# A change to a kernel

A Trainium2 kernel in raw Bass. Each change is traced through the code before it is run; then its result is given, and at the end why.

## The kernel

This version passes the check below. Parts that the changes do not touch are left out, as marked.

~~~python
import concourse.bass as bass
from concourse import mybir
from contextlib import ExitStack
def gnn_ffn_kernel(nc, x, src, dst, W1_l, b1, W1_r, W2_l, b2, W2_r, wr, br, F1, fb1, F2, fb2, out):
    fp32, f32r = mybir.dt.float32, mybir.dt.float32r
    i32, u32 = mybir.dt.int32, mybir.dt.uint32
    ALU, ACT, AX = mybir.AluOpType, mybir.ActivationFunctionType, mybir.AxisListType
    ds = bass.ds
    N, D = x.shape
    E = dst.shape[0]
    H = F1.shape[1]
    P = 128
    KD, KH = D // P, H // P
    R, TN = 125, 4
    GN = R * TN
    NG = N // GN
    NE, TE, EC = 100, 5, P
    NT = N // NE
    NC = N // R
    EPS = 1e-5
# ... lines 21 to 28 stand in the diff
    rec = nc.dram_tensor("edge_records", [2 * E + 2 * EC, 4], fp32).ap()
    h_dram = nc.dram_tensor("hidden", [N, D], fp32).ap()
# ... lines 31 to 36 stand in the diff
        def sb(name, shape, dt=fp32):
            return ctx.enter_context(nc.sbuf_tensor("sb_" + name, shape, dt))
        def sems(prefix, names):
            return {n: ctx.enter_context(nc.semaphore(prefix + n)) for n in names.split()}
        ident, ones = sb("ident", [P, P]), sb("ones", [P, P])
        ones_r = sb("ones_r", [2, P], f32r)
        iota_n, tile_base = sb("iota_n", [P, GN]), sb("tile_base", [P, NT])
        tri = sb("tri", [R, R])
        col_rank = sb("col_rank", [R, NC])
        lane = sb("lane", [R, 2])
# ... lines 47 to 50 left out
        w_hi = {n: sb(n + "_hi", [P, KD, D], f32r) for n in convs}
        w_lo = {n: sb(n + "_lo", [P, KD, D], f32r) for n in convs}
# ... lines 53 to 64 left out
        X, XN = sb("X", [P, 2, TN, D]), sb("XN", [P, 2, TN, D])
        G, GB = sb("G", [P, 2, TE, D]), sb("GB", [P, 2, TE, D])
        O = sb("O", [R, 2, TN, D])
        S = sb("S", [P, 2, TE, NE])
        idx = sb("idx", [P, 2, TE], u32)
# ... lines 70 to 73 left out
        U = sb("U", [P, 4 * 2 * KD * GN], f32r)
        part = 2 * KD * GN
        XTH, XTL, ATH, ATL = (U[:, n * part:(n + 1) * part].rearrange("p (s k n) -> p s k n", s=2, k=KD)
                              for n in range(4))
        HTH, HTL = (U[:, n * KH * GN:(n + 1) * KH * GN].rearrange("p (h n) -> p h n", h=KH) for n in range(2))
        CTH, CTL = sb("CTH", [P, KD, GN], f32r), sb("CTL", [P, KD, GN], f32r)
        GL = sb("GL", [P, 2, GN])
        BG, X2, YO = X[0:R], XN[0:R], G[0:R, :, 0:TN, :]
# ... lines 82 to 93 stand in the diff
        blk_last_i, blk_last = sb("blk_last_i", [1, R], i32), sb("blk_last", [1, R])
        near_i, near = sb("near_i", [R, 2], i32), sb("near", [R, 2])
        thr, blk_f, blk_cnt, lo_f = (sb(n, [R, TN]) for n in ("thr", "blk_f", "blk_cnt", "lo_f"))
        blk_u, lo_i = sb("blk_u", [R, TN], u32), sb("lo_i", [R, TN], i32)
        CH_MAX = -(-E // EC)
# ... lines 99 to 101 left out
        fix_start, fix_chunks, fix_before = (sb(n, [1, NG], i32) for n in ("fix_start", "fix_chunks", "fix_before"))
        fix_list, fix_num = sb("fix_list", [1, NG], i32), sb("fix_num", [1, 1], i32)
        place, place_col = sb("place", [1, NG]), sb("place_col", [NG, 1])
        fix_rec = sb("fix_rec", [EC, 4])
        fix_sums = stage[:, 0:(KD + 1) * GN].rearrange("p (d n) -> p d n", d=KD + 1)
        WIDE = NC + 1
        def wides(t, n, dt=fp32):
            flat = t[0:R].rearrange("p s k d -> p (s k d)")
# ... lines 110 to 124 stand in the diff
        def rows_of(t, g):
            return t.rearrange("(g k p) d -> g p k d", k=TN, p=R)[ds(g, 1)].rearrange("g p k d -> (g p) k d")
        def operand(e, n):
            own = (n < KD) == (e is b)
            return own, n % KD, n % KD + (0 if own else KD)
        dst_blk, src_blk = (t.rearrange("(p j) -> p j", p=R) for t in (dst, src))
        dst_i, src_i = wx[0].bitcast(i32), wx[1].bitcast(i32)
        flat = "p k n -> p (k n)"
        weights = [(w, KD, stage[:, n * KD * D:(n + 1) * KD * D], w_hi[c], w_lo[c])
                   for n, (c, w) in enumerate(zip(convs, (W1_l, W1_r, W2_l, W2_r)))]
        weights += [(F1, KD, stage[:, :], f1_hi, f1_lo), (F2, KH, stage[:, :], f2_hi, f2_lo)]
        @block.sync
        def _(sp):
            sp.dma_start(dst_i, dst_blk).then_inc(q["dst_in"], 16)
            sp.dma_start(src_i, src_blk).then_inc(q["src_in"], 16)
            sp.wait_ge(q["near_set"], 1)
            sp.dma_start(near_i[1:R, 0:1], dst_blk[0:R - 1, EB - 1:EB]).then_inc(q["near_in"], 16)
# ... lines 142 to 161 stand in the diff
                if not first:
                    sp.wait_ge(a["xn"], g - 1)
                sp.dma_start(X[0:R, s], rows_of(x, g)).then_inc(a[f"x{s}"], 16)
            def load_records(g, s4):
                _, starts = nc.values_load_multi_w_load_instructions(lo_row[0:1, ds(TE * g, TE)], engines=[mybir.EngineType.SP],
                                                                     min_val=0, max_val=E)
                for j, start in enumerate(starts):
                    sp.dma_start(edge_tab[:, ds(TE * g + j, 1), :].rearrange("p a w -> p (a w)"),
                                 rec[ds(start, EC), :]).then_inc(a[f"rec{s4}"], 16)
# ... lines 171 to 193 left out
            def repair(f, second):
                sp.wait_ge(q["fix_ok"], 1)
                num = sp.value_load(fix_num[0:1, 0:1], min_val=0, max_val=NG)
                with sp.If(num > 0):
                    with sp.Fori(0, num) as k:
# ... lines 199 to 202 left out
                        sp.dma_start(X[0:R, 0], rows_of(x, g)).then_inc(f["rows"], 16)
                        sp.dma_start(XN[0:R, 0], rows_of(h_dram if second else x, g)).then_inc(f["rows"], 16)
                        with sp.Fori(0, chunks) as j:
                            sp.wait_ge(f["free"], before + j + 1)
                            sp.dma_start(fix_rec[:, :], rec[ds(start + EC * j, EC), :]).then_inc(f["rec"], 16)
# ... lines 208 to 210 left out
                        sp.sem_inc(f["landed"], 1)
                sp.sem_inc(f["done"], 1)
# ... lines 213 to 217 left out
            def load_xb(g, s, first):
# ... lines 219 to 221 left out
                sp.dma_start(X[0:R, s], rows_of(x, g)).then_inc(b[f"x{s}"], 16)
# ... lines 223 to 240 left out
                if g - 1 < NG:
                    load_xb(g - 1, (g - 1) % 2, False)
            for s in range(2):
                sp.wait_ge(b[f"st{s}"], 16 * (NG // 2))
            repair(fb, True)
# ... lines 246 to 251 stand in the diff
            def wait_apart(done, count):
                pool.wait_ge(done, count)
                gp.tensor_tensor(pool_scrap[:, :], ones[0:1, 0:1], ones[0:1, 0:1], ALU.mult)
            def iota(t, pattern, base, mult):
                return gp.iota(t, pattern, base=base, channel_multiplier=mult, allow_small_or_imprecise_dtypes=True)
            gp.memset(ident[:, :], 0.0)
            gp.memset(tri[:, :], 1.0).then_inc(q["pool_step"], 1)
            pool.wait_ge(q["pool_step"], 1)
            gp.affine_select(out=ident[:, :], in_=ident[:, :], compare_op=ALU.not_equal, fill=1.0, base=0,
# ... lines 261 to 269 left out
            iota(lane[:, 1:2], [[0, 1]], NC, NC).then_inc(q["pool_const"], 1)
            for n, t in enumerate((b1, b2, fb2)):
                gp.dma_start(bias_in[:, n, :], t.rearrange("(a d) -> a d", a=1).broadcast_to([2, D])).then_inc(q["bias_ld"], 16)
            gp.dma_start(fb1_col[:, :], fb1.rearrange("(h p) -> p h", p=P)).then_inc(q["bias_ld"], 16)
            gp.dma_start(wr_row[:, :], wr.rearrange("d a -> a d").broadcast_to([R, D])).then_inc(q["bias_ld"], 16)
            gp.dma_start(br_col[:, :], br.rearrange("(a d) -> a d", a=1).broadcast_to([R, 1])).then_inc(q["bias_ld"], 16)
            pool.wait_ge(q["blk_idx"], 1)
            for k in range(TN):
                gp.indirect_dma_start(out=wg[k].bitcast(i32), out_offset=None, in_=dst_blk,
                                      in_offset=bass.IndirectOffsetOnAxis(ap=blk_u[:, k:k + 1], axis=0),
                                      bounds_check=R - 1, oob_is_err=False).then_inc(q["row_in"], 16)
            def fetch(out_t, table, offsets, done):
                for j in range(offsets.shape[1]):
                    gp.indirect_dma_start(out=out_t[:, j], out_offset=None, in_=table,
                                          in_offset=bass.IndirectOffsetOnAxis(ap=offsets[:, j:j + 1], axis=0),
                                          bounds_check=N - 1, oob_is_err=False).then_inc(done, 16)
            def edge_sources(g, s, done):
                gp.tensor_copy(idx[:, s, :], edge_tab[:, ds(TE * g, TE), 0].bitcast(i32)).then_inc(done, 1)
                wait_apart(done, g + 1)
# ... lines 289 to 300 left out
            def repair(f, second):
                pool.wait_ge(q["fix_ok"], 1)
                num = pool.value_load(fix_num[0:1, 0:1], min_val=0, max_val=NG)
                with pool.If(num > 0):
                    with pool.Fori(0, num) as k:
# ... lines 306 to 308 left out
                        with pool.Fori(0, chunks) as j:
                            pool.wait_ge(f["rec"], 16 * (before + j) + 16)
                            pool.sem_inc(q["waited"], 1)
                            gp.tensor_copy(idx[:, 0, 0:1], fix_rec[:, 0:1].bitcast(i32)).then_inc(f["idx"], 1)
                            pool.wait_ge(f["idx"], before + j + 1)
                            pool.sem_inc(q["waited"], 1)
                            fetch((GB if second else G)[:, 0], h_dram if second else x, idx[:, 0, 0:1], q["fix_ga"])
                            pool.wait_ge(q["fix_ga"], 16)
                            gp.inc_swdge_sem([q["fix_ga"]], [16], mode="sub")
                            pool.sem_inc(f["in"], 1)
                pool.wait_ge(f["done"], 1)
# ... lines 320 to 322 left out
            def gather_h(g, s, first):
                if not first:
                    pool.wait_ge(b["A"], 2 * g - 2)
                edge_sources(g, s, b["idx"])
                fetch(GB[:, s], h_dram, idx[:, s], b[f"ga{s}"])
            for g in range(4):
                gather_h(g, g % 2, g < 2)
            with pool.Fori(2, NG // 2) as i:
# ... lines 331 to 338 stand in the diff
                gp.tensor_copy(iq[:, s, :], q_tab[:, ds(TN * n, TN)]).then_inc(c["idx"], 1)
                wait_apart(c["idx"], n + 1)
                fetch(SG[:, s], stat_dram, iq[:, s], c[f"g{s}"])
                fetch(BG[:, s], out, ig[:, s], c[f"g{s}"])
            def store_selected(done, s):
                pool.wait_ge(c["y"], 2 * done)
                gp.tensor_copy(isc[:, s, :], n_tab[:, ds(TN * done - TN, TN)]).then_inc(c["sidx"], 1)
                wait_apart(c["sidx"], done)
                for k in range(TN):
# ... lines 348 to 364 stand in the diff
                pool.wait_ge(c[f"sc{s}"], 16 * TN * octs)
        @block.vector
        def _(dve):
            v = nc.vector
            taken = {}
            def after(ins, on):
                taken[on.name] = taken.get(on.name, 0) + 1
                ins.then_inc(on, 1)
                dve.wait_ge(on, taken[on.name])
            def weight_low(n):
                _, _, at, hi, lo = weights[n]
                dve.wait_ge(q["w_hi"], n + 1)
                after(v.tensor_tensor(lo[:, :, :].rearrange(flat), at, hi[:, :, :].rearrange(flat).bitcast(fp32),
                                      ALU.subtract), q["w_lo"])
            st = q["dve_step"]
            v.memset(edge_tab[:, 0, :], 0.0)
            v.memset(MV[:, :, :, :], 0.0)
            v.memset(SG[:, :, :, :], 0.0)
            v.memset(eps_col[:, :], EPS)
            v.memset(pad_rec[:, :], 0.0)
# ... lines 385 to 390 stand in the diff
            dve.wait_ge(q["dst_in"], 16)
            v.tensor_copy(dst_f, dst_i)
            dve.wait_ge(q["near_in"], 48)
            v.tensor_copy(blk_last[:, :], blk_last_i[:, :]).then_inc(q["blk_last_ok"], 1)
            after(v.tensor_copy(near[:, :], near_i[:, :]), st)
            v.tensor_tensor(goes_on[:, 1:EB], dst_f[:, 1:EB], dst_f[:, 0:EB - 1], ALU.is_equal)
            v.tensor_tensor(goes_on[:, 0:1], dst_f[:, 0:1], near[:, 0:1], ALU.is_equal)
            after(v.tensor_tensor(goes_on[:, EB:EB + 1], dst_f[:, EB - 1:EB], near[:, 1:2], ALU.is_equal), st)
# ... lines 399 to 407 left out
            after(v.tensor_copy(run_end[:, 2:3], to_end[:, 0:1]), q["ends"])
            dve.wait_ge(q["pool_const"], 1)
            dve.wait_ge(q["blk_all"], 1)
            for k in range(TN):
                v.tensor_scalar(wgb[k][:, 0:R], banks[0][0:R, 0:R], thr[:, k:k + 1], 0.0, ALU.is_lt, ALU.add,
                                accum_out=blk_f[:, k:k + 1])
            after(v.memset(carry_row[:, :, :], 0.0), st)
            after(v.tensor_copy(blk_u[:, :], blk_f[:, :]), q["blk_idx"])
            weight_low(0)
            dve.wait_ge(q["ends_in"], 16)
# ... lines 418 to 421 left out
            after(v.tensor_copy(carry_row[:, 1, 0:R - 1], scan_row[:, 1, 1:R]), q["carries"])
            dve.wait_ge(q["bias_ld"], 16 * 6)
# ... lines 424 to 431 left out
            dve.wait_ge(q["carry_ld"], 16)
# ... lines 433 to 438 left out
            dve.wait_ge(q["src_in"], 16)
            after(v.tensor_copy(stat[:, :, 0].bitcast(i32), src_i), q["rec_done"])
            dve.wait_ge(q["row_in"], 16 * TN)
            for k in range(TN):
                v.tensor_scalar(wgb[k], wg[k].bitcast(i32), thr[:, k:k + 1], 0.0, ALU.is_lt, ALU.add,
                                accum_out=blk_cnt[:, k:k + 1])
            after(v.tensor_copy(lane_cnt[:, :], ones[0:R, 0:1]), st)
            after(v.scalar_tensor_tensor(lo_f[:, :], blk_f[:, :], float(EB), blk_cnt[:, :], ALU.mult, ALU.add), st)
            after(v.tensor_copy(lo_i[:, :], lo_f[:, :]), q["lo_done"])
            weight_low(len(convs))
            dve.wait_ge(q["lo_in"], 16)
            flag, first, number, chunk_f, listed, until, key = (t[:, :] for t in grp)
# ... lines 451 to 470 left out
            after(v.tensor_tensor(place[:, :], key, flag, ALU.mult), q["place"])
            v.tensor_tensor(number, until, listed, ALU.subtract)
            dve.wait_ge(q["listed"], 1)
            after(v.tensor_copy(place_col[:, :], banks[1][0:NG, 0:1]), st)
            after(v.tensor_scalar(place_at, iota_n[0:NG, 1:NG + 1], place_col[:, 0:1], None, ALU.is_equal), q["place"])
            v.tensor_copy(fix_before[:, :], number)
            v.tensor_copy(fix_num[:, :], fix_sum[:, :])
            dve.wait_ge(q["listed"], 2)
            after(v.tensor_scalar(fix_list[:, :], banks[2][0:1, 0:NG], float(-N), 0.0, ALU.add, ALU.max), st)
            dve.sem_inc(q["fix_ok"], 1)
            for f in (fa, fb):
                dve.sem_inc(f["free"], 1)
            weight_low(len(convs) + 1)
            def low_parts(g, s, e, blocks):
                for n in blocks:
                    own, d, bank = operand(e, n)
                    hi, lo = (XTH, XTL) if own else (ATH, ATL)
                    dve.wait_ge(e["hi"], 2 * KD * g + n + 1)
                    v.tensor_tensor(lo[:, s, d, :], banks[bank][:, 0:GN], hi[:, s, d, :].bitcast(fp32),
                                    ALU.subtract).then_inc(e["lo"], 1)
            def edge_ends(g, s, e, first):
                if not first:
                    dve.wait_ge(e["A"], KD * (g - 1))
                v.scalar_tensor_tensor(S[:, s], iota_n[:, :].rearrange("p (j n) -> p j n", j=TE), tile_base[:, ds(TE * g, 1)],
                                       edge_tab[:, ds(TE * g, TE), 1:2].broadcast_to([P, TE, NE]),
                                       ALU.add, ALU.is_equal).then_inc(e["S"], 1)
            def stats_a(g, s, turn):
# ... lines 498 to 506 left out
                for k in range(TN + TE):
                    rows = R if k < TN else P
# ... lines 509 to 538 left out
            def counted(on, base, per):
                n = [0]
                def step_(ins):
# ... lines 542 to 545 left out
                    dve.sem_inc(q["waited"], 1)
                return step_, n
            def repair(f, second):
                CHUNK_STEPS, ROW_STEPS = (4 if second else 7), (21 if second else 13)
                dve.wait_ge(q["fix_ok"], 1)
                num = dve.value_load(fix_num[0:1, 0:1], min_val=0, max_val=NG)
                with dve.If(num > 0):
                    with dve.Fori(0, num) as k:
# ... lines 554 to 558 left out
                        with dve.Fori(0, chunks) as j:
                            chunk, n = counted(f["step"], CHUNK_STEPS * (before + j), CHUNK_STEPS)
                            dve.wait_ge(f["in"], before + j + 1)
                            dve.sem_inc(q["waited"], 1)
# ... lines 563 to 570 left out
                            v.tensor_scalar(S[:, 0].rearrange("p k n -> p (k n)"), iota_n[:, :], edge_at[:, 0, 0:1], None,
                                            ALU.is_equal).then_inc(f["op"], 1)
# ... lines 573 to 575 left out
                            dve.sem_inc(f["free"], 1)
# ... lines 577 to 583 left out
                        dve.wait_ge(f["rows"], 32 * k + 32)
                        dve.sem_inc(q["waited"], 1)
# ... lines 586 to 594 left out
                        if not second:
# ... lines 596 to 599 left out
                            last.then_inc(f["row_in"], 1)
                        else:
                            dve.sem_inc(f["row_in"], 1)
# ... lines 603 to 608 left out
                        last.then_inc(f["lo"], 1)
                        dve.wait_ge(f["D"], k + 1)
                        for m in range(TN // 2):
                            rows = (X[0:R, 0] if second else O[:, 0])[:, 2 * m:2 * m + 2, :].rearrange("p k d -> p (k d)")
# ... lines 613 to 629 left out
            def x1_b(g, s, turn):
                dve.wait_ge(b["D"], g + 1)
                dve.wait_ge(b[f"x{s}"], 16 * (turn + 1))
                for m in range(TN // 2):
                    rows = X[0:R, s, 2 * m:2 * m + 2, :].rearrange("p k d -> p (k d)")
# ... lines 635 to 658 left out
            def router_b(g, s):
# ... lines 660 to 671 left out
                v.tensor_scalar(stat[:, ds(TN * g, TN), 2], wdot[:, s, :], br_col[:, 0:1], None, ALU.add).then_inc(b["tab"], 1)
# ... lines 673 to 682 left out
            dve.wait_ge(fa["done"], 1)
# ... lines 684 to 694 left out
            dve.wait_ge(b["base"], NG)
            repair(fb, True)
            dve.wait_ge(fb["done"], 1)
            dve.wait_ge(b["tab"], NG)
            cs = c["step"]
# ... lines 700 to 705 stand in the diff
            after(v.tensor_scalar(half_i, bits, 16, None, ALU.logical_shift_right), cs)
            after(v.tensor_copy(hi, half_i), cs)
            after(v.tensor_scalar(half_i, bits, 2 ** HALF_BITS - 1, None, ALU.bitwise_and), cs)
            after(v.tensor_copy(lo, half_i), cs)
            after(v.tensor_scalar(scrap, stat[:, :, 1], 1.0, None, ALU.add), cs)
            after(v.reciprocal(rank, scrap), cs)
            v.memset(stat[:, :, 3], 0.0)
            after(v.tensor_tensor(stat[:, :, 1], stat[:, :, 1], rank, ALU.mult), c["stat_done"])
            def search(data, level):
# ... lines 715 to 717 left out
                with dve.Fori(0, DIGITS // 2) as i:
                    for m in range(2):
                        n = 2 * i + (DIGITS * level + m)
                        for j in range(3):
                            last = v.tensor_scalar(wg[3 + j], data, trial[:, j:j + 1], 0.0, ALU.is_ge, ALU.add,
                                                   accum_out=lane_cnt3[:, j:j + 1])
                        last.then_inc(c["counted"], 1)
                        v.tensor_scalar(steps[1 - m][:, :], steps[m][:, :], 0.25, None, ALU.mult)
                        dve.wait_ge(c["total"], n + 1)
                        v.tensor_scalar(reach[:, :], banks[0][0:R, 0:3], float(KSEL), 0.0, ALU.is_ge, ALU.add,
                                        accum_out=digit[:, :]).then_inc(c["cand"], 1)
                        dve.wait_ge(c["cand"], 3 * n + 1)
                        v.scalar_tensor_tensor(found[:, :], digit[:, :], steps[m][:, 0:1], found[:, :], ALU.mult,
                                               ALU.add).then_inc(c["cand"], 1)
                        dve.wait_ge(c["cand"], 3 * n + 2)
                        v.tensor_scalar(trial[:, :], steps[1 - m][:, :], found[:, 0:1], None, ALU.add).then_inc(c["cand"], 1)
                        dve.wait_ge(c["cand"], 3 * n + 3)
            search(hi, 0)
            v.tensor_scalar(above, hi, found[:, 0:1], None, ALU.is_gt)
            after(v.tensor_scalar(equal, hi, found[:, 0:1], None, ALU.is_equal), cs)
            after(v.scalar_tensor_tensor(rank, lo, 1.0, equal, ALU.add, ALU.mult), cs)
            after(v.scalar_tensor_tensor(upto, above, float(2 ** (HALF_BITS + 1)), rank, ALU.mult, ALU.add), cs)
# ... lines 740 to 747 stand in the diff
            after(v.tensor_copy(rank, banks[1][0:R, 0:NC]), cs)
            after(v.tensor_tensor_scan(upto, scrap, col_sum, 0.0, ALU.mult, ALU.add), cs)
# ... lines 750 to 763 stand in the diff
                v.tensor_scalar(m8far[:, :], m8[:, :], 0.0, FAR, ALU.is_equal, ALU.mult)
                v.match_replace(key, m8[:, :], key, 0.0).then_inc(c["max8"], 1)
                dve.wait_ge(c["max8"], 2 * m + 2)
                v.tensor_scalar(n_tab[:, ds(OCT * m, OCT)], m8[:, :], float(-R), lane[:, 0:1], ALU.mult, ALU.add)
# ... lines 768 to 773 stand in the diff
                    dve.wait_ge(c["T"], KD * (n - 1))
                for k in range(TN):
                    last = v.tensor_scalar(X2[:, s, k, :], BG[:, s, k, :], SG[:, s, k, 0:1], SG[:, s, k, 1:2],
                                           ALU.subtract, ALU.mult)
                last.then_inc(c["x2"], 1)
            def low_c(n):
                for d in range(KD):
                    dve.wait_ge(c["hiT"], KD * n + d + 1)
                    v.tensor_tensor(CTL[:, d, :], banks[d][:, 0:GN], CTH[:, d, :].bitcast(fp32), ALU.subtract).then_inc(c["loT"], 1)
            def hidden_c(n, first):
                for h in range(KH):
# ... lines 785 to 789 left out
                    v.tensor_tensor(HTL[:, h, :], GL[:, h % 2, :], HTH[:, h, :].bitcast(fp32), ALU.subtract).then_inc(c["hlo"], 1)
            def result_c(n, s, turn, first, m):
# ... lines 792 to 794 left out
                for k in (2 * m, 2 * m + 1):
                    last = v.scalar_tensor_tensor(YO[:, s, k, :], banks[6 + m][0:R, (k % 2) * D:(k % 2) * D + D],
                                                  SG[:, s, k, 2:3], BG[:, s, k, :], ALU.mult, ALU.add)
                last.then_inc(c["y"], 1)
            def turn_c(n, s, turn, first):
                hidden_c(n, first and s == 0)
                norm_c(n + 1, 1 - s, turn + s, first and s == 0)
                result_c(n, s, turn, first, 0)
# ... lines 803 to 815 stand in the diff
        def _(act):
            s_ = nc.scalar
            def high_parts(g, s, e, first, blocks):
                for n in blocks:
                    own, d, bank = operand(e, n)
# ... lines 821 to 823 left out
                    s_.activation((XTH if own else ATH)[:, s, d, :], banks[bank][:, 0:GN], ACT.Copy).then_inc(e["hi"], 1)
# ... lines 825 to 850 left out
            def load_weight(n):
                w, k, at, _, _ = weights[n]
                if n >= len(convs):
                    act.wait_ge(q["w_lo"], n)
                act.dma_start(at.rearrange("p (k n) -> p k n", k=k), w.rearrange("(k p) n -> p k n", p=P)).then_inc(q["w_ld"], 16)
            for n in range(len(convs)):
                load_weight(n)
            for n, (_, _, at, hi, _) in enumerate(weights):
                if n >= len(convs):
                    load_weight(n)
                    act.wait_ge(q["w_ld"], 16 * (n + 1))
                else:
                    act.wait_ge(q["w_ld"], 16 * len(convs))
                s_.activation(hi[:, :, :].rearrange(flat), at, ACT.Copy).then_inc(q["w_hi"], 1)
# ... lines 865 to 887 left out
            def repair(f, second):
                act.wait_ge(q["fix_ok"], 1)
# ... lines 890 to 902 left out
                act.wait_ge(f["done"], 1)
# ... lines 904 to 928 left out
            with act.Fori(2, NG // 2 - 1) as i:
                turn_b(2 * i, 0, i, 4)
                turn_b(2 * i + 1, 1, i, 4)
            turn_b(NG - 2, 0, NG // 2 - 1, 4)
            turn_b(NG - 1, 1, NG // 2 - 1, 4, True)
            for s in range(2):
# ... lines 935 to 941 stand in the diff
                    if not first and d == 0:
                        act.wait_ge(c["h1"], KH * n)
                    s_.activation(CTH[:, d, :], banks[d][:, 0:GN], ACT.Copy).then_inc(c["hiT"], 1)
            def turn_c(n, first):
                for h in range(KH):
                    act.wait_ge(c["h1"], KH * n + h + 1)
                    if not first or h >= 2:
                        act.wait_ge(c["hlo"], KH * n + h - 1)
                    s_.activation(GL[:, h % 2, :], banks[2 + h % 4][:, 0:GN], ACT.Gelu_apprx_tanh,
                                  bias=fb1_col[:, h:h + 1]).then_inc(c["gelu"], 1)
                high_c(n + 1, False)
# ... lines 953 to 959 left out
        def _(pe):
            t = nc.tensor
            pe.wait_ge(q["blk_last_ok"], 1)
            pe.wait_ge(q["pool_const"], 1)
            t.matmul(banks[0][0:R, 0:R], ones[0:1, 0:R], blk_last[:, :], start=True, stop=True).then_inc(q["blk_all"], 1)
            pe.wait_ge(q["place"], 1)
            t.matmul(banks[1][0:NG, 0:1], place[:, :], ones[0:1, 0:1], start=True, stop=True).then_inc(q["listed"], 1)
            pe.wait_ge(q["place"], 2)
            t.matmul(banks[2][0:1, 0:NG], lane[0:NG, 0:1], place_at, start=True, stop=True).then_inc(q["listed"], 1)
            pe.wait_ge(q["w_lo"], len(convs))
# ... lines 970 to 973 left out
            def transposes(rows, done):
                for d in range(KD):
                    for k in range(TN):
                        last = t.transpose(banks[d][:, R * k:R * k + R], rows[0:R, k, P * d:P * d + P], ident[0:R, 0:R])
                    last.then_inc(done, 1)
            def neighbours(edges, s, done):
                for d in range(KD):
# ... lines 981 to 983 left out
                    last.then_inc(done, 1)
            def dense(s, bias, wl, wr_, done):
                for k in range(TN):
                    o = banks[4 + 2 * s + k // 2][0:R, (k % 2) * D:(k % 2) * D + D]
                    t.matmul(o, ones_r[:, 0:R], bias_r[:, bias, :], start=True, stop=False)
                    for d in range(KD):
                        at = slice(R * k, R * k + R)
                        three(o, XTH[:, s, d, at], XTL[:, s, d, at], w_hi[wr_][:, d, :], w_lo[wr_][:, d, :], False)
                        last = three(o, ATH[:, s, d, at], ATL[:, s, d, at], w_hi[wl][:, d, :], w_lo[wl][:, d, :], d == KD - 1)
                last.then_inc(done, 1)
            def inputs_a(g, s, first):
                pe.wait_ge(a["gn"], g + 1)
                pe.wait_ge(a["S"], g + 1)
                if not first:
                    pe.wait_ge(a["lo"], 2 * KD * g - KD)
                neighbours(GB[:, s], s, a["A"])
                pe.wait_ge(a["xn"], g + 1)
                if not first:
                    pe.wait_ge(a["lo"], 2 * KD * g)
                transposes(XN[:, s], a["T"])
            def outputs_a(g, s, first):
                pe.wait_ge(a["lo"], 2 * KD * (g + 1))
# ... lines 1006 to 1019 left out
            def inputs_b(g, s, turn, first):
                pe.wait_ge(b[f"h{s}"], 16 * (turn + 1))
                if not first:
                    pe.wait_ge(b["lo"], 2 * KD * g - KD)
# ... lines 1024 to 1026 left out
                if not first:
                    pe.wait_ge(b["lo"], 2 * KD * g)
                neighbours(GB[:, s], s, b["A"])
            def outputs_b(g, s, first):
                pe.wait_ge(b["lo"], 2 * KD * (g + 1))
# ... lines 1032 to 1034 left out
            def repair(f, second):
                pe.wait_ge(q["fix_ok"], 1)
                num = pe.value_load(fix_num[0:1, 0:1], min_val=0, max_val=NG)
                with pe.If(num > 0):
                    with pe.Fori(0, num) as k:
# ... lines 1040 to 1042 left out
                        with pe.Fori(0, chunks) as j:
                            pe.wait_ge(f["op"], before + j + 1)
                            for d in range(KD + 1):
                                rows = GB[:, 0, 0, P * d:P * d + P] if d < KD else ones[:, :]
# ... lines 1047 to 1049 left out
                        pe.wait_ge(f["row_in"], k + 1)
                        transposes(XN[:, 0], f["T"])
                        pe.wait_ge(f["lo"], k + 1)
                        dense(0, int(second), "w2l" if second else "w1l", "w2r" if second else "w1r", f["D"])
                pe.wait_ge(f["done"], 1)
# ... lines 1055 to 1066 left out
            outputs_b(NG - 1, 1, False)
            pe.wait_ge(b["x1s"], NG)
            repair(fb, True)
            for level in range(2):
                with pe.Fori(0, DIGITS) as i:
# ... lines 1072 to 1086 stand in the diff
                    pe.wait_ge(c["loT"], KD * n)
                transposes(X2[:, s], c["T"])
            def turn_c(n, s, first):
                pe.wait_ge(c["loT"], KD * (n + 1))
                for h in range(KH):
                    if not first or h >= 4:
                        pe.wait_ge(c["gelu"], KH * n + h - 3)
                    o = banks[2 + h % 4][:, 0:GN]
                    for d in range(KD):
                        at = slice(P * h, P * h + P)
                        t.matmul(o, f1_hi[:, d, at], CTH[:, d, :], start=(d == 0), stop=False)
                        t.matmul(o, f1_hi[:, d, at], CTL[:, d, :], start=False, stop=False)
                        last = t.matmul(o, f1_lo[:, d, at], CTH[:, d, :], start=False, stop=(d == KD - 1))
                    last.then_inc(c["h1"], 1)
                for k in range(TN):
                    if k == TN - 1:
                        rows_c(n + 1, 1 - s, False)
                    if not first and k % 2 == 0:
                        pe.wait_ge(c["y"], 2 * n - 1 + k // 2)
                    o = banks[6 + k // 2][0:R, (k % 2) * D:(k % 2) * D + D]
                    t.matmul(o, ones_r[:, 0:R], bias_r[:, 2, :], start=True, stop=False)
                    for h in range(KH):
                        if k == 0:
                            pe.wait_ge(c["hlo"], KH * n + h + 1)
                        at = slice(R * k, R * k + R)
                        last = three(o, HTH[:, h, at], HTL[:, h, at], f2_hi[:, h, :], f2_lo[:, h, :], h == KH - 1)
                    if k % 2:
                        last.then_inc(c["m2a" if k == 1 else "m2b"], 1)
# ... lines 1115 to 1137 left out
~~~

## The check

Each version is built for the chip and then run in the instruction-level simulator with its race detector on. The run must end, and the outputs must be finite and agree with the reference within bounds. A version can fail by a data race, a semaphore race, a deadlock, NaN or inf, wrong values, a read of memory that it has not written, or a refusal by the build. The simulator fills memory that was never written with NaN and refuses most reads of bytes that still belong to an earlier tile.

## Change 1, to the kernel above

~~~diff
--- before.py
+++ after.py
@@ -21,8 +21,12 @@
     KSEL = N // 2 - 1
     EB = E // R
     OCT = 8
-    OCT_MAX = NC // OCT
-    OCT_MIN = -(-KSEL // (R * OCT))
+    MAIN_OCTS = -(-KSEL // (R * OCT))
+    MAIN = MAIN_OCTS * OCT
+    REST_OCTS = -(-(KSEL // NC + 1) * (NC - MAIN) // (R * OCT))
+    OVER_OCTS = 4
+    OVER = OVER_OCTS * OCT
+    OVER_MAX = -(-(NC - MAIN) // OVER)
     FAR = 1.0e6
     HALF_BITS = 16
     DIGITS = HALF_BITS // 2
@@ -31,6 +35,7 @@
     ends_dram = nc.dram_tensor("run_ends", [5, R], fp32).ap()
     carry_dram = nc.dram_tensor("run_carries", [2, R], fp32).ap()
     lo_dram = nc.dram_tensor("tile_starts", [NT], i32).ap()
+    rest_dram = nc.dram_tensor("rest_rows", [(REST_OCTS + 1) * OCT * R, 2], i32).ap()
     stat_dram = nc.dram_tensor("row_stats", [N, 4], fp32).ap()
     ctx = ExitStack()
     with ctx:
@@ -82,12 +87,15 @@
         SG = sb("SG", [R, 2, TN, 4])
         ig, iq, isc = (sb(n, [R, 2, TN], u32) for n in ("ig", "iq", "isc"))
         m8, m8far = sb("m8", [R, OCT]), sb("m8far", [R, OCT])
-        n_tab, q_tab = sb("n_tab", [R, (OCT_MAX + 1) * OCT], u32), sb("q_tab", [R, (OCT_MAX + 1) * OCT], u32)
+        n_tab, q_tab = (sb(n, [R, (MAIN_OCTS + REST_OCTS + 1) * OCT], u32) for n in ("n_tab", "q_tab"))
+        over_rows, over_at = sb("over_rows", [R, OVER, 2], u32), sb("over_at", [R, OVER], u32)
+        over_cnt, over_first = sb("over_cnt", [R, 1]), sb("over_first", [R, 1])
         found, digit, lane_cnt, need = (sb(n, [R, 1]) for n in ("found", "digit", "lane_cnt", "need"))
         trial, reach, lane_cnt3 = (sb(n, [R, 3]) for n in ("trial", "reach", "lane_cnt3"))
         steps = [sb(f"steps{n}", [R, 3]) for n in range(2)]
-        lane_max = sb("lane_max", [1, 1])
-        oct_f, oct_i, oct_n = sb("oct_f", [1, 1]), sb("oct_i", [1, 1], i32), sb("oct_n", [1, 1], i32)
+        lane_max, oct_f, over_f = (sb(n, [1, 1]) for n in ("lane_max", "oct_f", "over_f"))
+        rest_f, steps_f = sb("rest_f", [1, REST_OCTS]), sb("steps_f", [1, OVER_MAX])
+        oct_n, over_n = sb("oct_n", [1, 1], i32), sb("over_n", [1, 1], i32)
         run_end = sb("run_end", [R, 5])
         run_row, carry_row, scan_row = sb("run_row", [1, 5, R]), sb("carry_row", [1, 2, R]), sb("scan_row", [1, 2, R])
         carry_in = sb("carry_in", [R, 2])
@@ -110,15 +118,16 @@
             return [flat[:, i * WIDE:i * WIDE + NC] for i in range(n)]
         wx, wxn, wg, wgb = wides(X, 5), wides(XN, 5), wides(G, 6), wides(GB, 6)
         place_at = GB[0:NG].rearrange("p s k d -> p (s k d)")[:, 0:NG]
+        no_row = wgb[5].bitcast(i32)
         goes_on = XN[0:R].rearrange("p s k d -> p (s k d)")[:, 0:WIDE]
         banks = [ctx.enter_context(nc.psum_tensor(f"ps_{i}", [P, 512], fp32)) for i in range(8)]
-        q = sems("q_", "dst_in src_in near_in pool_step pool_const bias_ld w_ld w_hi w_lo ends ends_out ends_in carries "
-                       "fix_ok fix_ga place listed carries_out carry_ld blk_last_ok blk_all blk_idx row_in lo_done lo_out lo_in rec_done rec_out dve_step near_set waited")
+        q = sems("q_", "dst_in src_in near_in pool_step pool_const bias_ld w_ld w_hi w_lo ends dram_out ends_in carries "
+                       "rest_set rest_out fix_ok fix_ga place listed carry_ld blk_last_ok blk_all blk_idx row_in lo_done lo_in rec_done rec_out dve_step near_set waited")
         a = sems("a_", "x0 x1 rec0 rec1 rec2 rec3 st0 st1 ga0 ga1 idx stats aggr sqrt rstd nmr nme xn gn S T A D hi lo h")
         fix_names = "done free rec idx in step aggr sqrt op sums rows row_step row_aggr row_sqrt row_in T lo D res st landed"
         fa, fb = sems("fa_", fix_names), sems("fb_", fix_names)
         b = sems("b_", "h0 h1 x0 x1 ga0 ga1 st0 st1 idx S Sw T A D hi lo x1s stats aggr sqrt rstd nmr dot prod tab base")
-        c = sems("c_", "step counted total cand tie_in tie_sums lanes all_max octs stat_done stat_out max8 tab8 idx sidx g0 g1 sc0 sc1 "
+        c = sems("c_", "step counted total cand octs over8 over rest_in stat_done stat_out max8 tab8 idx sidx g0 g1 sc0 sc1 "
                        "x2 T hiT loT h1 gelu hhi hlo m2a m2b y")
         ctx.enter_context(nc.allow_non_contiguous_dma(reason="a few columns of the set-up"))
         block = ctx.enter_context(nc.Block())
@@ -142,20 +151,24 @@
             sp.dma_start(near_i[0:R - 1, 1:2], dst_blk[1:R, 0:1]).then_inc(q["near_in"], 16)
             sp.dma_start(blk_last_i[:, :], dst_blk[:, EB - 1:EB].rearrange("p a -> a p")).then_inc(q["near_in"], 16)
             sp.wait_ge(q["ends"], 1)
-            sp.dma_start(ends_dram.rearrange("c p -> p c"), run_end[:, :]).then_inc(q["ends_out"], 16)
-            sp.wait_ge(q["ends_out"], 16)
+            sp.dma_start(ends_dram.rearrange("c p -> p c"), run_end[:, :]).then_inc(q["dram_out"], 16)
+            sp.wait_ge(q["dram_out"], 16)
             sp.dma_start(run_row[:, :, :], ends_dram[None, :, :]).then_inc(q["ends_in"], 16)
             sp.wait_ge(q["carries"], 1)
-            sp.dma_start(carry_dram[None, :, :], carry_row[:, :, :]).then_inc(q["carries_out"], 16)
-            sp.wait_ge(q["carries_out"], 16)
+            sp.dma_start(carry_dram[None, :, :], carry_row[:, :, :]).then_inc(q["dram_out"], 16)
+            sp.wait_ge(q["dram_out"], 32)
             sp.dma_start(carry_in[:, :], carry_dram.rearrange("c p -> p c")).then_inc(q["carry_ld"], 16)
             sp.wait_ge(q["rec_done"], 1)
             sp.dma_start(rec[0:E, :].rearrange("(p j) w -> p j w", p=R), stat[:, :, :]).then_inc(q["rec_out"], 16)
             sp.dma_start(rec[E:E + EC, :], pad_rec[:, :]).then_inc(q["rec_out"], 16)
+            sp.wait_ge(q["rest_set"], 1)
+            sp.dma_start(rest_dram.rearrange("(p a) w -> p (a w)", p=R),
+                         no_row[:, 0:2 * (REST_OCTS + 1) * OCT]).then_inc(q["rest_out"], 16)
             sp.wait_ge(q["lo_done"], 1)
-            sp.dma_start(lo_dram.rearrange("(p k) -> p k", k=TN), lo_i[:, :]).then_inc(q["lo_out"], 16)
-            sp.wait_ge(q["lo_out"], 16)
+            sp.dma_start(lo_dram.rearrange("(p k) -> p k", k=TN), lo_i[:, :]).then_inc(q["dram_out"], 16)
+            sp.wait_ge(q["dram_out"], 48)
             sp.dma_start(lo_row[:, :], lo_dram[None, :]).then_inc(q["lo_in"], 16)
+            sp.wait_ge(q["rest_out"], 16)
             sp.wait_ge(q["rec_out"], 32)
             sp.wait_ge(q["lo_in"], 16)
             def load_x(g, s, first):
@@ -246,6 +259,15 @@
             sp.wait_ge(c["stat_done"], 1)
             sp.dma_start(stat_dram.rearrange("(p c) w -> p c w", p=R), stat[:, :, :]).then_inc(c["stat_out"], 16)
             sp.wait_ge(c["stat_out"], 16)
+            sp.wait_ge(c["octs"], 1)
+            octs = sp.value_load(oct_n[0:1, 0:1], min_val=MAIN_OCTS + 1, max_val=MAIN_OCTS + REST_OCTS)
+            overs = sp.value_load(over_n[0:1, 0:1], min_val=1, max_val=OVER_MAX)
+            sp.wait_ge(c["over"], 16 * OVER * overs)
+            sp.sem_inc(q["waited"], 1)
+            with sp.Fori(MAIN_OCTS, octs + 1) as m:
+                for w, tab in enumerate((n_tab, q_tab)):
+                    rows = rest_dram.rearrange("(m c p) w -> m p c w", c=OCT, p=R)[ds(m - MAIN_OCTS, 1), :, :, w]
+                    sp.dma_start(tab[:, ds(OCT * m, OCT)], rows.rearrange("m p c -> (m p) c").bitcast(u32)).then_inc(c["rest_in"], 16)
         @block.gpsimd
         def _(pool):
             gp = nc.gpsimd
@@ -331,8 +353,8 @@
                 for s in range(2):
                     gather_h(2 * i + s, s, False)
             repair(fb, True)
-            def fetch_selected(n, s, octs_made, first):
-                pool.wait_ge(c["tab8"], octs_made)
+            def fetch_selected(n, s, octs_made, first, rest=False):
+                pool.wait_ge(c["rest_in" if rest else "tab8"], 32 * octs_made if rest else octs_made)
                 if not first:
                     pool.wait_ge(c["y"], 2 * n - 2)
                 gp.tensor_copy(ig[:, s, :], n_tab[:, ds(TN * n, TN)])
@@ -348,17 +370,38 @@
                     gp.indirect_dma_start(out=out, out_offset=bass.IndirectOffsetOnAxis(ap=isc[:, s, k:k + 1], axis=0),
                                           in_=YO[:, s, k, :], in_offset=None,
                                           bounds_check=N - 1, oob_is_err=False).then_inc(c[f"sc{s}"], 16)
+            def list_over(step, first):
+                if not first:
+                    pool.wait_ge(c["over8"], 3 * OVER_OCTS * (step + 1))
+                    pool.sem_inc(q["waited"], 1)
+                for m in range(OVER_OCTS):
+                    if first:
+                        pool.wait_ge(c["over8"], 3 * m + 3)
+                    for k in range(OCT * m, OCT * m + OCT):
+                        gp.indirect_dma_start(out=rest_dram, out_offset=bass.IndirectOffsetOnAxis(ap=over_at[:, k:k + 1], axis=0),
+                                              in_=over_rows[:, k, :], in_offset=None,
+                                              bounds_check=(REST_OCTS + 1) * OCT * R - 1, oob_is_err=False).then_inc(c["over"], 16)
             pool.wait_ge(c["stat_out"], 16)
-            pool.wait_ge(c["octs"], 1)
-            octs = pool.value_load(oct_n[0:1, 0:1], min_val=OCT_MIN, max_val=OCT_MAX)
             fetch_selected(0, 0, 1, True)
             fetch_selected(1, 1, 1, True)
+            pool.wait_ge(q["rest_out"], 16)
+            list_over(0, True)
+            pool.wait_ge(c["octs"], 1)
+            octs = pool.value_load(oct_n[0:1, 0:1], min_val=MAIN_OCTS + 1, max_val=MAIN_OCTS + REST_OCTS)
+            overs = pool.value_load(over_n[0:1, 0:1], min_val=1, max_val=OVER_MAX)
+            with pool.Fori(1, overs) as i:
+                list_over(i, False)
             fetch_selected(2, 0, 2, False)
             store_selected(1, 0)
-            with pool.Fori(1, octs) as i:
+            with pool.Fori(1, MAIN_OCTS - 1) as i:
                 fetch_selected(2 * i + 1, 1, i + 1, False)
                 store_selected(2 * i, 1)
                 fetch_selected(2 * i + 2, 0, i + 2, False)
+                store_selected(2 * i + 1, 0)
+            with pool.Fori(MAIN_OCTS - 1, octs) as i:
+                fetch_selected(2 * i + 1, 1, MAIN_OCTS, False)
+                store_selected(2 * i, 1)
+                fetch_selected(2 * i + 2, 0, i + (2 - MAIN_OCTS), False, True)
                 store_selected(2 * i + 1, 0)
             store_selected(2 * octs, 1)
             for s in range(2):
@@ -385,6 +428,7 @@
             v.memset(wxn[1], 1.0)
             for k in range(TN):
                 v.memset(wg[k].bitcast(i32), N)
+            after(v.memset(no_row, N), q["rest_set"])
             after(v.memset(near_i[:, :], -1), q["near_set"])
             v.memset(pad_rec[:, 1:2], -FAR)
             dst_f, one, from_start, to_end, deg = wx[2], wxn[1], wxn[2], wxn[3], wxn[4]
@@ -700,6 +744,7 @@
             hi, lo, above, equal, flip, bits = wxn[0], wxn[1], wxn[2], wxn[3], wxn[4].bitcast(i32), wgb[0].bitcast(i32)
             half_i, strict, ties, scrap, key, rank = wgb[1].bitcast(i32), wgb[2], wgb[3], wgb[4], wgb[5], wg[0]
             col_sum, upto = wg[1], wg[2]
+            place_in_lane, all_keys, over_key = wgb[1], wgb[4], wg[5]
             w_bits = stat[:, :, 2].bitcast(i32)
             after(v.tensor_scalar(flip, w_bits, 31, -2 ** 31, ALU.arith_shift_right, ALU.bitwise_or), cs)
             after(v.tensor_tensor(bits, flip, w_bits, ALU.bitwise_xor), cs)
@@ -740,8 +785,8 @@
             after(v.tensor_scalar(lo, upto, -1.0, None, ALU.add), cs)
             search(lo, 1)
             v.tensor_scalar(ties, lo, found[:, 0:1], None, ALU.is_equal)
-            v.tensor_scalar(strict, lo, found[:, 0:1], 0.0, ALU.is_gt, ALU.add, accum_out=lane_cnt[:, :]).then_inc(c["tie_in"], 1)
-            dve.wait_ge(c["tie_sums"], 1)
+            v.tensor_scalar(strict, lo, found[:, 0:1], 0.0, ALU.is_gt, ALU.add, accum_out=lane_cnt[:, :]).then_inc(c["counted"], 1)
+            dve.wait_ge(c["total"], 2 * DIGITS + 1)
             v.tensor_copy(col_sum, banks[2][0:R, 0:NC])
             after(v.tensor_scalar(need[:, :], banks[0][0:R, 0:1], -1.0, float(KSEL), ALU.mult, ALU.add), cs)
             v.memset(scrap, 1.0)
@@ -750,14 +795,13 @@
             after(v.tensor_tensor(upto, upto, col_sum, ALU.subtract), cs)
             after(v.tensor_tensor(rank, upto, rank, ALU.add), cs)
             after(v.scalar_tensor_tensor(scrap, rank, need[:, 0:1], ties, ALU.is_lt, ALU.mult), cs)
-            after(v.scalar_tensor_tensor(rank, strict, 1.0, scrap, ALU.mult, ALU.add, accum_out=lane_cnt[:, :]), c["lanes"])
-            v.tensor_tensor(key, rank, col_rank[:, :], ALU.mult)
-            dve.wait_ge(c["all_max"], 1)
-            after(v.tensor_reduce(lane_max[:, :], banks[3][0:1, 0:R], AX.X, ALU.max), cs)
-            after(v.tensor_scalar(oct_f[:, :], lane_max[:, :], float(OCT - 1), None, ALU.add), cs)
-            after(v.tensor_copy(oct_i[:, :], oct_f[:, :]), cs)
-            after(v.tensor_scalar(oct_n[:, :], oct_i[:, :], 3, None, ALU.logical_shift_right), c["octs"])
-            octs = dve.value_load(oct_n[0:1, 0:1], min_val=OCT_MIN, max_val=OCT_MAX)
+            v.memset(upto, 1.0)
+            after(v.tensor_tensor(rank, strict, scrap, ALU.add), cs)
+            after(v.tensor_tensor_scan(place_in_lane, upto, rank, 0.0, ALU.mult, ALU.add), cs)
+            v.tensor_scalar(over_cnt[:, :], place_in_lane[:, NC - 1:NC], float(-MAIN), 0.0, ALU.add, ALU.max).then_inc(c["counted"], 1)
+            after(v.tensor_tensor(all_keys, rank, col_rank[:, :], ALU.mult), cs)
+            after(v.scalar_tensor_tensor(key, place_in_lane, MAIN + 0.5, all_keys, ALU.is_lt, ALU.mult), cs)
+            after(v.tensor_tensor(over_key, all_keys, key, ALU.subtract), cs)
             def next_eight(m):
                 v.max(m8[:, :], key).then_inc(c["max8"], 1)
                 dve.wait_ge(c["max8"], 2 * m + 1)
@@ -768,6 +812,21 @@
                 v.scalar_tensor_tensor(q_tab[:, ds(OCT * m, OCT)], m8far[:, :], lane[:, 1:2], m8[:, :], ALU.add,
                                        ALU.subtract).then_inc(c["tab8"], 1)
                 dve.wait_ge(c["tab8"], m + 1)
+            def next_over(step):
+                for m in range(OVER_OCTS):
+                    at, done = slice(OCT * m, OCT * m + OCT), 3 * (OVER_OCTS * step + m)
+                    v.max(m8[:, :], over_key).then_inc(c["over8"], 1)
+                    dve.wait_ge(c["over8"], done + 1)
+                    v.tensor_scalar(m8far[:, :], m8[:, :], 0.0, FAR, ALU.is_equal, ALU.mult)
+                    v.match_replace(over_key, m8[:, :], over_key, 0.0).then_inc(c["over8"], 1)
+                    dve.wait_ge(c["over8"], done + 2)
+                    v.tensor_scalar(over_rows[:, at, 0], m8[:, :], float(-R), lane[:, 0:1], ALU.mult, ALU.add)
+                    v.scalar_tensor_tensor(over_rows[:, at, 1], m8far[:, :], lane[:, 1:2], m8[:, :], ALU.add, ALU.subtract)
+                    last = v.scalar_tensor_tensor(over_at[:, at], iota_n[0:R, at], over_first[:, 0:1], m8far[:, :], ALU.add, ALU.add)
+                    last.then_inc(c["over8"], 1)
+                    dve.wait_ge(c["over8"], done + 3)
+                    dve.sem_inc(q["waited"], 1)
+                v.tensor_scalar(over_first[:, :], over_first[:, :], float(OVER), None, ALU.add)
             def norm_c(n, s, turn, first):
                 dve.wait_ge(c[f"g{s}"], 2 * 16 * TN * (turn + 1))
                 if not first:
@@ -803,13 +862,33 @@
                 low_c(n + 1)
                 result_c(n, s, turn, first, 1)
             next_eight(0)
+            dve.wait_ge(c["total"], 2 * DIGITS + 2)
+            v.tensor_reduce(lane_max[:, :], banks[7][0:1, 0:R], AX.X, ALU.max)
+            v.tensor_copy(over_first[:, :], banks[7][0:R, P:P + 1])
+            after(v.tensor_copy(oct_f[:, :], banks[7][0:1, P + 1:P + 2]), cs)
+            v.tensor_scalar(rest_f[:, :], tile_base[0:1, 0:REST_OCTS * (R * OCT // NE):R * OCT // NE], oct_f[:, 0:1], 0.0,
+                            ALU.is_lt, ALU.add, accum_out=need[0:1, :])
+            after(v.tensor_scalar(steps_f[:, :], iota_n[0:1, 0:OVER * OVER_MAX:OVER], lane_max[:, 0:1], 0.0,
+                                  ALU.is_lt, ALU.add, accum_out=over_f[:, :]), cs)
+            v.tensor_scalar(over_n[:, :], over_f[:, :], 1.0, None, ALU.max)
+            after(v.tensor_scalar(oct_n[:, :], need[0:1, :], 1.0, float(MAIN_OCTS), ALU.max, ALU.add), c["octs"])
+            octs = dve.value_load(oct_n[0:1, 0:1], min_val=MAIN_OCTS + 1, max_val=MAIN_OCTS + REST_OCTS)
+            overs = dve.value_load(over_n[0:1, 0:1], min_val=1, max_val=OVER_MAX)
             next_eight(1)
             norm_c(0, 0, 0, True)
             low_c(0)
+            next_over(0)
+            with dve.Fori(1, overs) as i:
+                dve.wait_ge(c["over"], 16 * OVER * i)
+                dve.sem_inc(q["waited"], 1)
+                next_over(i)
             turn_c(0, 0, 0, True)
             turn_c(1, 1, 0, True)
-            with dve.Fori(1, octs) as i:
+            with dve.Fori(1, MAIN_OCTS - 1) as i:
                 next_eight(i + 1)
+                turn_c(2 * i, 0, i, False)
+                turn_c(2 * i + 1, 1, i, False)
+            with dve.Fori(MAIN_OCTS - 1, octs) as i:
                 turn_c(2 * i, 0, i, False)
                 turn_c(2 * i + 1, 1, i, False)
         @block.scalar
@@ -935,7 +1014,7 @@
                 base_b(NG - 2 + s, s, NG // 2 - 1, False)
             repair(fb, True)
             act.wait_ge(c["octs"], 1)
-            octs = act.value_load(oct_n[0:1, 0:1], min_val=OCT_MIN, max_val=OCT_MAX)
+            octs = act.value_load(oct_n[0:1, 0:1], min_val=MAIN_OCTS + 1, max_val=MAIN_OCTS + REST_OCTS)
             def high_c(n, first):
                 for d in range(KD):
                     act.wait_ge(c["T"], KD * n + d + 1)
@@ -1072,15 +1151,17 @@
                     pe.wait_ge(c["counted"], i + (DIGITS * level + 1))
                     t.matmul(banks[0][0:R, 0:3], ones[0:R, 0:R], lane_cnt3[:, :], start=True, stop=True).then_inc(c["total"], 1)
             ties = wgb[3]
-            pe.wait_ge(c["tie_in"], 1)
+            pe.wait_ge(c["counted"], 2 * DIGITS + 1)
             t.matmul(banks[0][0:R, 0:1], ones[0:R, 0:R], lane_cnt[:, :], start=True, stop=True)
             t.matmul(banks[1][0:R, 0:NC], tri[:, :], ties, start=True, stop=True)
-            t.matmul(banks[2][0:R, 0:NC], ones[0:R, 0:R], ties, start=True, stop=True).then_inc(c["tie_sums"], 1)
-            pe.wait_ge(c["lanes"], 1)
-            t.matmul(banks[3][0:1, 0:R], lane_cnt[:, :], ident[0:R, 0:R], start=True, stop=True).then_inc(c["all_max"], 1)
+            t.matmul(banks[2][0:R, 0:NC], ones[0:R, 0:R], ties, start=True, stop=True).then_inc(c["total"], 1)
+            pe.wait_ge(c["counted"], 2 * DIGITS + 2)
+            t.matmul(banks[7][0:1, 0:R], over_cnt[:, :], ident[0:R, 0:R], start=True, stop=True)
+            t.matmul(banks[7][0:R, P:P + 1], tri[:, :], over_cnt[:, :], start=True, stop=True)
+            t.matmul(banks[7][0:R, P + 1:P + 2], ones[0:R, 0:R], over_cnt[:, :], start=True, stop=True).then_inc(c["total"], 1)
             pe.wait_ge(q["w_lo"], len(weights))
             pe.wait_ge(c["octs"], 1)
-            octs = pe.value_load(oct_n[0:1, 0:1], min_val=OCT_MIN, max_val=OCT_MAX)
+            octs = pe.value_load(oct_n[0:1, 0:1], min_val=MAIN_OCTS + 1, max_val=MAIN_OCTS + REST_OCTS)
             def rows_c(n, s, first):
                 pe.wait_ge(c["x2"], n + 1)
                 if not first:
~~~

### Trace

**Step 1. Inventory of the diff.**
- Constants: `MAIN_OCTS`, `MAIN`, `REST_OCTS`, `OVER_OCTS = 4`, `OVER = 32`, `OVER_MAX` replace the two oct bounds.
- New DRAM `rest_dram`, `[(REST_OCTS + 1) * OCT * R, 2]` i32.
- SBUF: resized `n_tab`, `q_tab`; new `over_rows`, `over_at`, `over_cnt`, `over_first`, `oct_f`, `over_f`, `rest_f`, `steps_f`, `over_n`; `no_row` aliases `wgb[5]`.
- Semaphores: `dram_out` merges three, `rest_set`, `rest_out`, `over8`, `over`, `rest_in` are new, `counted` and `total` absorb the tie and lane ones.
- SP: initial fill of `rest_dram`; later a loop that reads it into the two tables.
- Pool: `fetch_selected(..., rest)`, `list_over`, and a split main loop.
- DVE: lane prefix, two key sets, `next_over`, counts from bank 7, a split loop.
- ACT and PE: new load bounds; PE has three matmuls into bank 7.

**Step 2. Shapes.** N is not printed. `wgb[k][:, 0:R]` implies NC of at least 125. NC = 160 (N = 20000) serves as an example: KSEL = 9999, MAIN_OCTS = 10, MAIN = 80, REST_OCTS = ceil(63 * 80 / 1000) = 6, OVER_MAX = 3. The fill takes 2 * 7 * 8 = 112 columns of a 160-column `no_row`, and `rest_dram` has 7000 rows, 56 per partition times 2 words. The shapes agree. The worst overflow is at most (KSEL // NC + 1) lanes of NC - MAIN entries, which is what REST_OCTS covers.

**Step 3. Is `no_row` safe until stored?** `after(v.memset(no_row, N), q["rest_set"])` precedes the store. Printed set-up uses of GB reach `wgb[0..3]` and `place_at`, below column 5 * WIDE. SP passes `sp.wait_ge(q["rest_out"], 16)` before it loads records, and layer-one work on GB needs those records. The left-out set-up lines cannot be checked.

**Step 4. Can `dram_out` be met by the wrong DMA?** SP waits for 16, then 32, then 48, each before it issues the next DMA on that semaphore. Only one is ever in flight, so the merge is sound.

**Step 5. `counted` and `total`.** The two searches bring each to 2 * DIGITS. The tie step makes them 2 * DIGITS + 1, the overflow step 2 * DIGITS + 2. One engine increments each, and PE waits for each value before its own increment. `over_cnt` is written by the instruction that increments `counted`. No mismatch appears.

**Step 6. Bank 7.** Three matmuls write columns 0:125, 128 and 129, each with `start=True`. A start clears written-bits, not data, by the Trainium skill's "PSUM — Partial Sum Buffer", and none of the three accumulates later. DVE reads after `total` reaches its last value. The next PE write to bank 7 comes after `c["octs"]`, incremented by a later DVE instruction than those reads. No conflict.

**Step 7. The counts.** `tile_base[0:1, 0:60:10]` gives 0, 1000, ..., if the base is 100 per tile as `edge_ends` needs; comparing with the total gives its ceiling over 1000. `iota_n[0:1, 0:96:32]` gives 0, 32, 64 and the ceiling over 32. Both are floored at 1. `need` was last read before this point in waited order. `over_n` precedes `oct_n` in the DVE queue, and `oct_n` carries `octs`. The values fit the declared bounds.

**Step 8. Overflow keys.** `place_in_lane` is an inclusive prefix, so `< MAIN + 0.5` keeps 80 places for `key`; `over_key` holds the rest. `all_keys` overwrites `scrap` only after its last reader. `over_key` lies in G, aliased by `YO`, but `YO` is first written in `turn_c`, after all `next_over` calls. Empty places get FAR in `over_at`, above the bounds check, so they are skipped. Rows not filled keep N, out of bounds for both fetch and store. `tri` is left out; its use for 0-based tie ranks fits an exclusive prefix.

**Step 9. Is `over_rows` overwritten too early?** DVE step i waits `c["over"] >= 512 * i`. Pool cannot issue step i before `over8` reaches 12 * (i + 1), which needs DVE past that wait. So at the wait for 512 exactly 32 DMAs of 16 exist. The same holds for later steps. DVE's waits are exact. The scatter source is u32 and the destination i32; GpSimd DMAs may cast, and the values fit both.

**Step 10. The table reads on SP.** The loop is
`with sp.Fori(MAIN_OCTS, octs + 1) as m:` with two DMAs per trip, each `.then_inc(c["rest_in"], 16)`. There is no wait in it. With the smallest octs, MAIN_OCTS + 1 = 11, the trips are m = 10 and m = 11: four DMAs, 64 increments in all. At octs = 16 there are seven trips and 224 increments. The last trip addresses columns 128:136 of a 136-column table, inside.

**Step 11. Who waits on part of that?** Pool's second loop starts at i = 9 and calls `fetch_selected(20, 0, 1, False, True)`, thus `wait_ge(c["rest_in"], 32)`. It then reads `n_tab[:, 80:84]` and `q_tab[:, 80:84]`. The trip i = 10 waits for 64 at octs = 11, which is the total. At octs = 16 a middle trip i = 12 waits for 128 of 224.

**Step 12. Does 32 mean that the two m = 10 DMAs have landed?** SP may have issued all four by then. "DMA: Bandwidth & Descriptors" in the Trainium skill says that completion is not FIFO per issuing engine, and that two DMAs in flight on one semaphore let a wait pass on the later one's increments. For HWDGE unused engines' counts are added at once. With 125 partitions k is at most 5 if that is the slowest dimension on both sides, so about 11 per DMA come early: four DMAs can give 44 before any data lands. The wait for 32 is then met with columns 80:88 unwritten.

**Step 13. Does any other edge close this?** Pool also waits `c["y"] >= 2n - 2`, which DVE increments without any reference to `rest_in`. DVE, PE and ACT never wait on `rest_in`. SP does not wait between trips. Other printed streams alternate semaphores by slot (`g0`/`g1`, `sc0`/`sc1`, `rec0` to `rec3`) or wait for a full total; this one does neither. The suspicion stands, and since octs is always at least MAIN_OCTS + 1, the partial wait exists for every input.

**Step 14. Remaining hang check.** `next_eight` makes indices 0 to 9, `tab8` = 10, and pool waits for no more than MAIN_OCTS. Pool lists overflow after fetches 0 and 1, which is what DVE's `norm_c(0)` needs. Every engine runs to the same octs. No cycle appears.

**Step 15. Weighing.** The arithmetic and bounds hold on the printed lines. The certain structural fault is the partial wait on `rest_in` with later increments already in flight. It should be reported as a semaphore race; the consequent unordered read of the tables is the same fault seen as data. The left-out lines and the u32 to i32 scatter are smaller risks.

Verdict before the run: it fails with a semaphore race (chance of passing: 12 in 100).

### Result

The version failed with a semaphore race.

~~~text
SemaphoreRace: Pool (I-8125) waits for semaphore $232 c_rest_in >= 32, which can be met by SP (I-1567) (incremented it to 16), SP (I-1574) (incremented it to 32) and also by SP (I-1567) (incremented it to 48), SP (I-1574) (incremented it to 64): on hardware the wait may pass after either.
~~~

## Trying a fix

Step 12 found it. Pool's `rest_in` wait for 32 is meant to count SP's I-1567 and I-1574 of trip `m = MAIN_OCTS`; the next trip's increments to 48 and 64 are unordered. SP should hold each trip until earlier pairs have landed.

~~~diff
--- before.py
+++ after.py
@@ -266,4 +266,6 @@
             sp.sem_inc(q["waited"], 1)
             with sp.Fori(MAIN_OCTS, octs + 1) as m:
+                sp.wait_ge(c["rest_in"], 32 * (m - MAIN_OCTS))
+                sp.sem_inc(q["waited"], 1)
                 for w, tab in enumerate((n_tab, q_tab)):
                     rows = rest_dram.rearrange("(m c p) w -> m p c w", c=OCT, p=R)[ds(m - MAIN_OCTS, 1), :, :, w]
~~~

The first trip waits for 0 and each later one for exactly the 32 per trip already issued. Pool's wait for 32 then counts one landed pair, and later increments are ordered after it; SP's own wait has no extra increment in flight. Pool's last wait equals the total, so no hang appears. The remaining risk is a data race in the new tables or scatter that the first message hid. Chance of passing: 82 in 100.

The patched version passed the check.

The pass confirms that holding SP between trips removes the race and that no second fault lay behind it for the check to find; the patched version was not run on a chip. The patch cures the fault and gives up the overlap between trips' DMAs. A wait at the end of each trip, or Pool waiting for the full total (not run), would be another place. The added `sem_inc` on `waited` was not tested alone and is not proven necessary.

## Why change 1 failed

The deciding rule is in the Trainium skill's "DMA: Bandwidth & Descriptors": DMAs in flight on one semaphore can fill an earlier DMA's count. Before the change Pool's wait for the table columns was on `tab8` alone, which DVE increments once per eight columns and awaits before going on.

A chip could be harmed too: Pool could copy indices from `n_tab` and `q_tab` columns not yet landed, then fetch and scatter wrong rows (not run).

The trace in hindsight. Step 12 decided it, with steps 10 and 11 supplying the counts; step 13 found no other edge. One detail is false: step 1 lists `oct_f` as new, but the removed line `oct_f, oct_i, oct_n = sb("oct_f", [1, 1]), ...` shows that it existed before; nothing in the verdict rests on it. The 44 early increments follow from 125 partitions, k = 5 and 11 per DMA, four times (not run). The sizes in step 2 rest on an assumed `NC` of 160, but the finding needs only two trips. Steps 3 and 8 leaned on left-out set-up lines and `tri`. The patched version passes with the u32 to i32 scatter and the unseen set-up unchanged, which settles those doubts for the simulator only.

To carry over. When a loop issues DMAs that all increment one semaphore and another engine waits for a partial count, check that every increment which the count leaves out is ordered after that wait or after the increments that it counts. The issuer can wait for each trip's full count before it issues the next, as here; a wait for the full total or a semaphore for each transfer in flight also avoids the fault. Queue order does not make the count stand for the earliest transfers.
